# A change to a kernel

A Trainium2 kernel in raw Bass. Each change is traced through the code before it is run; then its result is given, and at the end why.

## The inputs

From the reference program:

~~~python
kernel_name = 'mk_conv_preact_d2_conv_nchw384_r2_38612b'
~~~

The reference program's inputs, by name, type and shape:

~~~text
x: float32 [4, 192, 32, 32]
L0_conv_ln_w: float32 [48]
L0_conv_ln_b: float32 [48]
L0_conv_w_qkv: float32 [80, 48]
L0_conv_bn1_g: float32 [80]
L0_conv_bn1_b: float32 [80]
L0_conv_bn1_m: float32 [80]
L0_conv_bn1_v: float32 [80]
L0_conv_w_proj: float32 [192, 192]
L0_conv_bn2_g: float32 [192]
L0_conv_bn2_b: float32 [192]
L0_conv_bn2_m: float32 [192]
L0_conv_bn2_v: float32 [192]
L1_conv_temperature: float32 [8, 1, 1]
L1_conv_qkv_w: float32 [576, 192]
L1_conv_proj_w: float32 [192, 192]
L1_conv_proj_b: float32 [192]
L1_conv_dw1_w: float32 [192, 192, 1, 1]
L1_conv_dw1_b: float32 [192]
L1_conv_dw2_w: float32 [192, 1, 3, 3]
L1_conv_dw2_b: float32 [192]
L1_conv_cp_in_w: float32 [32, 192, 1, 1]
L1_conv_cp_in_b: float32 [32]
L1_conv_ci1_w: float32 [32, 32, 1, 1]
L1_conv_ci1_b: float32 [32]
L1_conv_ci2a_w: float32 [32, 1, 3, 3]
L1_conv_ci2a_b: float32 [32]
L1_conv_ci2b_w: float32 [32, 1, 7, 7]
L1_conv_ci2b_b: float32 [32]
L1_conv_ci2c_w: float32 [32, 32, 1, 1]
L1_conv_ci2c_b: float32 [32]
L1_conv_cp_out_w: float32 [192, 32, 1, 1]
L1_conv_cp_out_b: float32 [192]
L1_conv_sp_in_w: float32 [96, 192, 1, 1]
L1_conv_sp_in_b: float32 [96]
L1_conv_sp_dw_w: float32 [96, 1, 3, 3]
L1_conv_sp_dw_b: float32 [96]
L1_conv_sp_out_w: float32 [192, 48, 1, 1]
L1_conv_sp_out_b: float32 [192]
~~~

## The kernel

This version passes the check below. Parts that the changes do not touch are left out, as marked.

~~~python
from contextlib import ExitStack
import numpy as np
import concourse.bass as bass
from concourse import mybir
F32 = mybir.dt.float32
F32R = mybir.dt.float32r
ALU = mybir.AluOpType
ACT = mybir.ActivationFunctionType
AX_X = mybir.AxisListType.X
B, C, HH, WW = 4, 192, 32, 32
N = HH * WW
P = 128
CH = C // 2
GROUP = C // 32
PD, QK = 48, 16
QKV = 2 * QK + PD
NKT = N // P
HB = N // 2
# ... lines 19 to 25 left out
SP2 = 64
SPN = SP2 + PD
# ... lines 28 to 50 left out
    at = {}
    for name, (parts, cols) in blocks.items():
        at[name] = (parts, start, cols)
# ... lines 54 to 61 left out
SLOT2, TURN2 = (0, 0, 0, 1), (0, 1, 2, 0)
# ... lines 63 to 67 left out
    def of(self, b):
        return self.sems[self.slot[b]]
class Tiles:
    pass
def build(nc, x, params, out):
    with ExitStack() as ctx:
# ... lines 74 to 86 left out
        def chain2(name, *counts):
            return chain(name, SLOT2, TURN2, counts)
# ... lines 89 to 166 left out
        def block1_tiles(i, on):
# ... lines 168 to 177 left out
            t.vt = sb(f"vt_{i}", [P, NKT, SP2], on=on)
# ... lines 179 to 217 left out
        def back_tiles(i):
            t = Tiles()
            t.th = sb(f"th_{i}", [P, 3, HB])
            t.gl = t.th[:].rearrange("p k n -> p (k n)")[0:SPN, 0:N]
            t.uu = sb(f"uu_{i}", [P, 3, HB])
            t.dd = sb(f"dd_{i}", [SPN, N])
# ... lines 224 to 232 left out
        def padded_tiles(i, t):
# ... lines 234 to 236 left out
            t.gmul = sb(f"gmul_{i}", [SPN, HB])
        one, back = [], []
        with ExitStack() as early:
            one.append(block1_tiles(0, early))
        front = front_tiles()
        back.append(back_tiles(0))
        with ExitStack() as early:
            one.append(block1_tiles(1, early))
        back.append(back_tiles(1))
        padded_tiles(1, back[1])
        padded_tiles(0, back[0])
        front.cpA = sb("cpA", [P, PW, PW])
        front.cpB = sb("cpB", [P, BH, PW])
        pair = [pair_tiles(i) for i in range(2)]
        score_ps = [(psR, psB), (psA, psB), (psA, psA), (psA, psA)]
        q_ps = [psR[:, 0:HB], psB[:, 0:HB], psO[:], psO[:]]
        k_ps = psA
        one[0].scoreT_ps, one[1].scoreT_ps = psR, psA
        cen_ps = [psR[:, 0:HB], psA[:, 0:HB], psR[:, 0:HB], psB[:, 0:HB]]
        norm_ps = [psR[:, HB:N], psO, psR[:, HB:N], psB[:, HB:N]]
        mean_ps = [psO[:, 24:48], psO, psS, psB[:, HB:N]]
        one[0].row_ps, one[1].row_ps = psR[:, HB:N], psO
        one[0].max_ps, one[1].max_ps = psR, psA
        one[0].den_ps, one[1].den_ps = psR[:, 0:HB], psA[:, 0:HB]
        one[0].y_ps, one[1].y_ps = psR, psA
        one[0].yB_ps, one[1].yB_ps = psS, psO
        one[0].gm_ps, one[1].gm_ps = psS, psO
        one[0].o_ps, one[1].o_ps = psS, psO
        back[0].R = [psR[:, 0:HB], psR[:, HB:N], psS[:]]
        back[1].R = [psA[:, 0:HB], psA[:, HB:N], psO[:]]
        TAIL = (2, 0, 1)
        s_w1, s_w2, s_w3 = sem("params1_loaded"), sem("params2_loaded"), sem("block2_params_loaded")
        s_vec = sem("channel_vectors_loaded")
        s_one = sem("slot1_constants")
        s_gm = sem("group_matrices_spread")
        s_zf = sem("front_borders_zeroed")
        s_zb = [sem(f"back_borders_zeroed_{i}") for i in range(2)]
        s_gav = sem("group_matrices_loaded")
        s_mem, s_fill = sem("vector_constants"), sem("pool_constants")
        s_isd = sem("setup_rsqrt")
        s_ln = sem("lnmat_ready")
        s_mark = sem("row_marks")
        s_xa0 = sem("first_image_half_normed")
        s_x0 = sem("first_image_attention_rows")
        s_hv, s_hp, s_hr = sem("first_rows_vector_steps"), sem("first_rows_means"), sem("first_rows_rstd")
        s_pe = sem("setup_products")
        s_su, s_su2 = sem("setup_vector_steps"), sem("setup2_vector_steps")
        x_in = [[sem(f"x_in_{h}_{b}") for h in range(2)] for b in range(B)]
        gav0, = chain1("group_products", 1)
        xc_s, var_s, rbp_s, qkp_s, mx_s, tm_s = chain1("block1_products", 1, 1, 1, 3, NKT, 1)
        st_s, = chain1("scores_t", NKT)
        pvd_s, dn_s, db_s, y_s, gav1 = chain1("attention_products", NKT, 1, 1, 1, 1)
        yb_s, = chain1("last_channels_out", 1)
        gst0, = chain1("channel_stats", 6)
        gmm0, = chain1("group_vector_steps", 4)
        pv_s, xn_s = chain1("norm_vector_steps", 1, 1)
        ql_s, vt_s, nm_s = chain1("block1_vector_steps", 2, 1, NKT + 3)
        dr_s, xo_s = chain1("attention_vector_steps", 1, 2)
        x2_s, = chain1("block1_out", 2)
        gst1, gmm1 = chain1("block1_out_stats", 6, 4)
        xa_s, sq_s, rb_s = chain1("norm_scalar_steps", 2, 1, 1)
        qk_s, qm_s, ex_s, oc_s = chain1("block1_scalar_steps", 2, 2, NKT, 1)
        xm_s, = chain1("relu_normed", 2)
        grr0, = chain1("group_rstd", 1)
        rT_s, = chain1("norm_rstd", 1)
        grr1, = chain1("block1_out_rstd", 1)
        gst, gav_s, gmm, grr = (gst0, gst1), (gav0, gav1), (gmm0, gmm1), (grr0, grr1)
        (xtp_s, gp_s, tup_s, sc_s, kn_s, kr_s, at_s, mp_s) = chainf("front_products", 3, 2, 2, 1, 1, 1, 1, 1)
        uh_s, = chainf("t_head_products", 1)
        tw_s, = chainf("t_weight_products", 1)
        (tt_s, cip_s, ca_s, cb_s, cm_s, ap_s, op_s) = chain2("back_products", 1, 1, 1, 1, 1, 1, 1)
        apb_s, = chain2("attended_last_channels", 1)
        opb_s, = chain2("proj2_last_channels", 1)
        (ge_s, prd_s, nrm_s, dk_s, sm_s, mae_s, mce_s) = chainf("front_vector_steps", 2, 1, 1, 2, 8, 1, 3)
        (tpc_s, ci_s, pr_s, g2_s, uu_s, zz_s, oo_s) = chain2("back_vector_steps", 2, 5, 1, 1, 3, 3, 3)
        (xte_s, tue_s, rk_s, se_s, ate_s, mte_s) = chainf("front_scalar_steps", 3, 2, 1, 2, 1, 4)
        (tpa_s, t4_s, ue_s, gt_s, ae_s) = chain2("back_scalar_steps", 2, 1, 4, 2, 3)
        rn_s, = chainf("inverse_norms", 1)
        tpd_s, = chain2("t_shifted_copies", 32)
        ud_s, = chain2("ci2a_shifted_copies", 48)
        X_s, = chainf("normed2", 2)
        c1_s, = chainf("conv1_products", 2)
        spi_s, spo_s = chain2("spatial_products", 2, 2)
        cv_s, = chainf("conv2_steps", 16)
        dv_s, gu_s = chain2("spatial_vector_steps", 8, 2)
        ce_s, = chainf("conv1_padded", 5)
        cf_s, = chainf("conv2_first_tap", 2)
        spe_s, df_s, gl_s, th_s = chain2("spatial_scalar_steps", 2, 1, 2, 3)
        s_out = [sem(f"out_stored_{b}") for b in range(B)]
        bn1 = par("bn1")
        b_dw2, b_cp, b_pr = vec[:, :, 0:1], vec[:, :, 2:3], vec[:, :, 3:4]
        g2v, b2v, m2v, v2v = (vec[:, :, k] for k in range(4, 8))
        def wide(t):
            return t[:, 0:2, :].rearrange("p n c -> p (n c)")
        def rows(n):
            return slice(n * CB, (n + 1) * CB)
        def packed(g):
            return slice(g * SP2, g * SP2 + 2 + 3 * QK)
        def thirds(t):
            return t.rearrange("p (g r) -> p g r", g=2)[:, :, 2:2 + 3 * QK].rearrange("p g (j c) -> p g j c", j=3)
        n_vec, n_w3 = 16 * 4, 16 * 12
        n_zf, n_zb = 12, 9
        block = ctx.enter_context(nc.Block())
        @block.sync
        def _(sp):
            def twice(src):
                return src.unsqueeze(0).broadcast_to([2] + list(src.shape))
            def blocks_of(dst, name, w, done):
                src = dram(name)
                sp.dma_start(dst[0:CH, 0, :], src[0:CH, 0:w]).then_inc(done, 16)
                sp.dma_start(dst[CH:P, 0, :], src[0:P - CH, w:2 * w]).then_inc(done, 16)
                sp.dma_start(dst[:, 1, :], twice(src[P - CH:CH, w:2 * w])).then_inc(done, 16)
            def load_x(b):
                xb = x[b].rearrange("h c n -> (h c) n")
                lo = 0 if b else PD
                sp.dma_start(wide(xs[b])[lo:P, :], xb[lo:P, :]).then_inc(x_in[b][0], 16)
                for n in range(2):
                    sp.dma_start(xs[b][rows(n), 2, :], xb[P:C, n * HB:(n + 1) * HB]).then_inc(x_in[b][1], 16)
            def load_x0_rows():
                sp.dma_start(wide(xs[0])[0:PD, :], x[0].rearrange("h c n -> (h c) n")[0:PD, :]).then_inc(s_x0, 16)
            def load_params1():
                sp.dma_start(wt[:, 0:N1], params[:, 0:N1]).then_inc(s_w1, 16)
            def load_blocks():
                blocks_of(wq, "wqkT", 2 * C, s_w3)
                blocks_of(wspi, "w_spi", SPN, s_w3)
                blocks_of(wpr, "w_pr", C, s_w3)
            def load_biases():
                bias = dram("row_dw1_b")[CH:CH + 1, :].rearrange("o c -> c o")
                sp.dma_start(bdw1[:, 0:1], bias[0:P, :]).then_inc(s_w3, 16)
                sp.dma_start(bdw1[:, 1:2], twice(bias[P:C, :])).then_inc(s_w3, 16)
                bias = dram("row_cp_in_b")[CH:CH + 1, :].rearrange("o c -> c o")
                sp.dma_start(bcp[:],
                             bias.unsqueeze(0).broadcast_to([4, C6, 1])).then_inc(s_w3, 16)
            def shift_t(c):
                tp = back[SLOT2[c]].tp
                sp.wait_ge(*tpa_s(c, 2))
                sp.wait_ge(*tpc_s(c, 2))
                for j in (1, 2):
                    lo, hi = PW, PW * (1 + HH)
                    sp.dma_start(tp[j * C6:(j + 1) * C6, lo - j:hi - j], tp[0:C6, lo:hi]).then_inc(tpd_s.of(c), 16)
            def shift_u(c):
                up = back[SLOT2[c]].up
                sp.wait_ge(*ue_s(c, 4))
                for j in (1, 2, 3):
                    lo, hi = UW * 9, UW * (9 + HH)
                    sp.dma_start(up[j * C6:(j + 1) * C6, lo - 3 * j:hi - 3 * j],
                                 up[0:C6, lo:hi]).then_inc(ud_s.of(c), 16)
            def store(c):
                ob = out[c].rearrange("h c n -> (h c) n")
                for n in range(2):
                    sp.wait_ge(*oo_s(c, n + 1))
                    sp.dma_start(ob[0:P, n * HB:(n + 1) * HB], xs[c][:, n, :]).then_inc(s_out[c], 16)
                sp.wait_ge(*oo_s(c, 3))
                for n in range(2):
                    sp.dma_start(ob[P:C, n * HB:(n + 1) * HB], xs[c][rows(n), 2, :]).then_inc(s_out[c], 16)
            load_x0_rows()
            load_params1()
            load_x(0)
            load_x(1)
            sp.dma_start(wt[:, N1:N2], params[:, N1:N2]).then_inc(s_w2, 16)
            load_blocks()
            for i in range(2, B):
                load_x(i)
            load_biases()
            shift_t(0)
# ... lines 402 to 415 left out
        def _(pe):
            mm = nc.tensor.matmul
            def columns(o, w, x, start=True, stop=True):
                half = o.shape[0] // 2
                for j in range(2):
                    p = slice(j * half, (j + 1) * half) if o.shape[0] == P else slice(j * SP2, min((j + 1) * SP2, o.shape[0]))
# ... lines 422 to 451 left out
            def setup2_proj():
                pe.wait_ge(s_su2, 6)
                wp = par2("wproj")
                for h in range(2):
                    o = slice(HB + h * CH, HB + (h + 1) * CH)
                    mm(psA[:, o], wp[:, h, 0:P], dinv2[:, h, :], start=True, stop=True)
                for n in range(2):
                    for h in range(2):
                        o = slice(HB + C + h * CH, HB + C + (h + 1) * CH)
# ... lines 461 to 498 left out
            def spread(src, ps):
                for t in range(4):
                    for n in range(2):
                        last = mm(ps[rows(n), t * P:(t + 1) * P],
                                  src[:, 2 * t + n:2 * t + n + 1].broadcast_to([P, SP2]), ident,
# ... lines 504 to 509 left out
            def q_product(b):
# ... lines 511 to 517 left out
                for n in range(2):
                    p = slice(n * SP2, n * SP2 + PD)
                    last = mm(q_ps[b][rows(n), :], qw[p, rows(n)], s.xn[p, :], start=True, stop=True)
                last.then_inc(qkp_s.of(b), 1)
            def k_product(b):
# ... lines 523 to 526 left out
                for n in range(2):
                    p = slice(n * SP2, n * SP2 + PD)
# ... lines 529 to 541 left out
            def score_rows(b, j):
# ... lines 543 to 549 left out
                o = slice((j // 2) * P, (j // 2 + 1) * P)
# ... lines 551 to 561 left out
            def max_rows(b):
                s = one[SLOT1[b]]
                pe.wait_ge(*nm_s(b, NKT + 3))
                for t in range(4):
                    for g in range(2):
                        last = mm(s.max_ps[g * SP2:g * SP2 + 2, t * P:(t + 1) * P], s.nmr[:, 4 * g + t, :].bitcast(F32), ident,
# ... lines 568 to 784 left out
            def sp_out_a(c):
                t = back[SLOT2[c]]
                pe.wait_ge(*gu_s(c, 2))
                for n in range(2):
                    p = slice(n * SP2, n * SP2 + PD)
                    last = columns(t.R[1 + n], par2("w_spo")[p, n, 0:P], t.gmul[p, :])
                last.then_inc(spo_s.of(c), 1)
            def sp_out_b(c):
                t = back[SLOT2[c]]
                pe.wait_ge(*th_s(c, 1))
                columns(t.R[1], wspoB[:].rearrange("p n c -> p (n c)"), t.gmul[:]).then_inc(spo_s.of(c), 1)
# ... lines 796 to 1193 left out
        def _(dve):
# ... lines 1195 to 1208 left out
            def group_matrices():
# ... lines 1210 to 1215 left out
                for n in range(2):
                    for j in range(2):
                        o = slice(n * CB + j * a, n * CB + (j + 1) * a)
                        i = slice((j + 1) * a, (j + 2) * a)
# ... lines 1220 to 1223 left out
            def setup_qkv():
# ... lines 1225 to 1229 left out
                for n in range(2):
                    v.tensor_scalar(wl[:, n, n * SP2:n * SP2 + PD], psA[0:QKV, 0:PD], inv1[:, 0:1], None, ALU.mult)
# ... lines 1232 to 1238 left out
            def setup_weights():
# ... lines 1240 to 1246 left out
                for n, p in enumerate((slice(0, SP2), slice(SP2, SPN + 1))):
# ... lines 1248 to 1370 left out
            def normed1_half():
# ... lines 1372 to 1374 left out
                v.tensor_scalar(s.xa[SP2:SPN, :], xs[0][0:PD, 1, :], h.gr[:], h.gb[:],
# ... lines 1376 to 1428 left out
            def attn_relu(b):
# ... lines 1430 to 1432 left out
                for n in range(2):
                    p = slice(n * SP2, n * SP2 + PD)
# ... lines 1435 to 1465 left out
                                    ALU.mult).then_inc(dk_s.of(c), 1)
                v.tensor_tensor(front.rq[:], front.rn[:, 0:2], par("temp"), ALU.mult).then_inc(sm_s.of(c), 1)
            def scaled_scores(c):
                dve.wait_ge(*kr_s(c, 1))
                dve.wait_ge(*sm_s(c, 1))
                for h in range(2):
                    v.scalar_tensor_tensor(front.sc[:, h, :], front.F[1][0:CH, h * CH:(h + 1) * CH], front.rq[:, h:h + 1],
                                           par("mask"), ALU.mult, ALU.add).then_inc(sm_s.of(c), 1)
                dve.wait_ge(*sm_s(c, 3))
                v.tensor_reduce(front.smx[:], front.sc[:], AX_X, ALU.max, negate=True).then_inc(sm_s.of(c), 1)
            def softmax_divide(c):
                dve.wait_ge(*se_s(c, 2))
                v.reciprocal(front.srec[:], front.ssum[:]).then_inc(sm_s.of(c), 1)
                dve.wait_ge(*sm_s(c, 5))
                v.tensor_tensor(front.wcs[:], par2("wcpT"), front.srec[:].unsqueeze(2).broadcast_to([CH, 2, C6]),
                                ALU.mult).then_inc(sm_s.of(c), 1)
                for h in range(2):
                    v.tensor_scalar(front.ds[:, h, :], ident[0:CH, 0:CH], front.srec[:, h:h + 1], None,
                                    ALU.mult).then_inc(sm_s.of(c), 1)
            def copy_uw(c):
                dve.wait_ge(*uh_s(c, 1))
                v.tensor_copy(front.uw[:], front.F[0][0:CH, 0:2 * C6].rearrange("p (h c) -> p h c", h=2)).then_inc(mae_s.of(c), 1)
            def copy_wmc(c):
                dve.wait_ge(*tw_s(c, 1))
                o = front.F[0][:, 2 * C6:4 * C6]
                v.tensor_copy(pair[c % 2].wmc[:, 0, :], o[:, 0:C6]).then_inc(mce_s.of(c), 1)
                for n in range(2):
                    v.tensor_copy(pair[c % 2].wmc[rows(n), 1 + n, :], o[rows(n), C6:2 * C6]).then_inc(mce_s.of(c), 1)
            def pad_t(c):
                t = back[SLOT2[c]]
                dve.wait_ge(*tt_s(c, 1))
                img = t.tp[:].rearrange("p (y x) -> p y x", x=PW)
                for q in (2, 3):
                    p = slice(q * C6, (q + 1) * C6)
                    v.tensor_scalar(img[0:C6, 1 + 8 * q:9 + 8 * q, 1:1 + WW],
                                    t.R[0][p, 0:QB].rearrange("p (y x) -> p y x", x=WW), bcp[p, 0:1], None,
                                    ALU.add).then_inc(tpc_s.of(c), 1)
            def ci1_scale(c):
                t = back[SLOT2[c]]
                dve.wait_ge(*cip_s(c, 1))
                v.tensor_scalar(t.ci1[:, 2:3], t.R[0][:, 0:1], 1.0 / N, par("b_ci1"), ALU.mult, ALU.add).then_inc(ci_s.of(c), 1)
            def ci1_weights(c):
                t = back[SLOT2[c]]
                dve.wait_ge(s_mem, 5)
                dve.wait_ge(*ci_s(c, 1))
                v.tensor_scalar(t.ci1[:, 0:2], parity[:], t.ci1[:, 2:3], None, ALU.mult).then_inc(ci_s.of(c), 1)
                dve.wait_ge(*ci_s(c, 2))
                for k in (2, 0, 1):
                    v.tensor_scalar(t.wco[:, k, :], par("wcoT"), t.ci1[:, k:k + 1], None,
                                    ALU.mult).then_inc(ci_s.of(c), 1)
            def channel_product(c):
                t = back[SLOT2[c]]
                dve.wait_ge(*cb_s(c, 1))
                v.scalar_tensor_tensor(t.pr4[:], t.R[0][:, 0:QB], bci2[:, 0:1], t.t4[:], ALU.add, ALU.mult,
                                       accum_out=t.psm[:]).then_inc(pr_s.of(c), 1)
            def gate_one(c):
                t = back[SLOT2[c]]
                dve.wait_ge(*gt_s(c, 2))
                v.tensor_scalar(t.gate2[:], t.gate[:], 1.0, None, ALU.add).then_inc(g2_s.of(c), 1)
            def conv2(c, k):
                tap, blk = k // 2 + 1, k % 2
                dy, dx = divmod(tap, 3)
                if tap > 1:
                    dve.wait_ge(*cv_s(c, k - 1))
                else:
                    dve.wait_ge(*cf_s(c, blk + 1))
                acc = (wide(pair[c % 2].cx), pair[c % 2].cx[:, 2, :])[blk].rearrange("p (y x) -> p y x", x=WW)
                img = (front.cpA[:, dy:dy + HH, dx:dx + WW], front.cpB[:, dy:dy + HH // 2, dx:dx + WW])[blk]
                v.scalar_tensor_tensor(acc, img, dw2w[:, blk, tap:tap + 1], acc, ALU.mult, ALU.add).then_inc(cv_s.of(c), 1)
            def sp_conv(c, k):
                t = back[SLOT2[c]]
                tap = k + 1
                dy, dx = divmod(tap, 3)
                if tap > 1:
                    dve.wait_ge(*dv_s(c, k))
                else:
                    dve.wait_ge(*df_s(c, 1))
# ... lines 1543 to 1554 stand in the diff
                dve.wait_ge(*th_s(c, k + 1))
                v.scalar_tensor_tensor(t.uu[:, k, :], t.th[:, k, :], 1.0, t.uu[:, k, :],
                                       ALU.add, ALU.mult).then_inc(uu_s.of(c), 1)
            def merge(c, k):
                t = back[SLOT2[c]]
                if k == 0:
                    dve.wait_ge(*g2_s(c, 1))
                dve.wait_ge(*uu_s(c, k + 1))
                v.scalar_tensor_tensor(t.uu[:, k, :], pair[c % 2].cx[:, k, :], t.gate2[:, k // 2:k // 2 + 1], t.uu[:, k, :],
                                       ALU.mult, ALU.add).then_inc(zz_s.of(c), 1)
            def result(c, k):
                t = back[SLOT2[c]]
                dve.wait_ge(*(op_s, opb_s)[k // 2](c, 1))
                v.scalar_tensor_tensor(xs[c][:, k, :], t.R[TAIL[k]], b_pr[:, k // 2, :], xs[c][:, k, :],
                                       ALU.add, ALU.add).then_inc(oo_s.of(c), 1)
            setup_zeros()
            first_stats(0)
            first_stats(1)
            setup_ln()
            first_moments()
            group_matrices()
            channel_stats(0, 0, 0)
            channel_stats(0, 0, 1)
            first_group()
            first_shift()
            normed1_half()
            channel_stats(0, 0, 2)
            moments(0, 0)
            setup_qkv()
            channel_stats(0, 1, 0)
            channel_stats(0, 1, 1)
            setup_marks()
            pixel_var(0)
            channel_stats(0, 1, 2)
            moments(0, 1)
            group_stats(0, 0)
            group_stats(0, 1)
            setup_weights()
            setup2_a()
            layer_norm(0)
            setup_bias()
            setup_slot1()
            q_low(0)
            k_low(0)
            v_copy(0)
            setup2_b()
            group_shift(0, 1)
            channel_stats(0, 2, 0)
            group_shift(0, 0)
            row_max(0, 0)
            row_max(0, 1)
            row_max(0, 2)
            row_max(0, 3)
            row_max(0, 4)
            row_max(0, 5)
            pixel_var(1)
            row_max(0, 6)
            row_max(0, 7)
            split_max(0)
            setup2_c()
            layer_norm(1)
            setup2_d()
            channel_stats(0, 2, 1)
            channel_stats(0, 2, 2)
            q_low(1)
            k_low(1)
            moments(0, 2)
            v_copy(1)
            row_max(1, 0)
            row_max(1, 1)
            channel_stats(0, 3, 0)
            row_max(1, 2)
            row_max(1, 3)
            row_max(1, 4)
            row_max(1, 5)
            channel_stats(0, 3, 1)
            row_max(1, 6)
# ... lines 1632 to 1638 left out
            channel_stats(1, 0, 0)
            channel_stats(1, 0, 1)
            block1_out(0, 1)
            channel_stats(1, 0, 2)
            moments(1, 0)
            group_stats(1, 0)
            group_shift(1, 0)
            normed(0)
            group_stats(0, 2)
            group_shift(0, 2)
            inverse_denominators(1)
            conv2(0, 0)
            attn_relu(1)
            conv2(0, 1)
            conv2(0, 2)
            conv2(0, 3)
            conv2(0, 4)
            conv2(0, 5)
            conv2(0, 6)
            block1_out(1, 0)
            block1_out(1, 1)
            channel_stats(1, 1, 0)
            pixel_var(2)
            channel_stats(1, 1, 1)
            conv2(0, 7)
            conv2(0, 8)
            conv2(0, 9)
            channel_stats(1, 1, 2)
            gram_copy(0, 0)
            moments(1, 1)
            gram_copy(0, 1)
            conv2(0, 10)
            conv2(0, 11)
            conv2(0, 12)
            times_w(0)
            group_stats(1, 1)
            layer_norm(2)
            clamp_norms(0)
            conv2(0, 13)
            conv2(0, 14)
            inverse_norms(0)
            conv2(0, 15)
            scaled_scores(0)
            moments(0, 3)
            group_shift(1, 1)
            softmax_divide(0)
            copy_uw(0)
            q_low(2)
            k_low(2)
            copy_wmc(0)
            normed(1)
            pad_t(0)
            v_copy(2)
            row_max(2, 0)
            ci1_scale(0)
            row_max(2, 1)
            ci1_weights(0)
            row_max(2, 2)
            row_max(2, 3)
            row_max(2, 4)
            row_max(2, 5)
            sp_conv(0, 0)
            gram_copy(1, 0)
            gram_copy(1, 1)
            row_max(2, 6)
            row_max(2, 7)
            split_max(2)
            sp_conv(0, 1)
            sp_conv(0, 2)
            sp_conv(0, 3)
            sp_conv(0, 4)
            sp_conv(0, 5)
            sp_conv(0, 6)
            conv2(1, 0)
            conv2(1, 1)
            conv2(1, 2)
# ... lines 1715 to 1722 stand in the diff
            conv2(1, 6)
            conv2(1, 7)
            channel_product(0)
            inverse_norms(1)
            scaled_scores(1)
            conv2(1, 8)
            conv2(1, 9)
            conv2(1, 10)
            softmax_divide(1)
            inverse_denominators(2)
            conv2(1, 11)
            copy_uw(1)
            conv2(1, 12)
            gate_one(0)
            attn_relu(2)
            conv2(1, 13)
            conv2(1, 14)
            gate_attended(0, 0)
            gate_attended(0, 1)
            copy_wmc(1)
            gate_attended(0, 2)
            merge(0, 0)
            merge(0, 1)
            merge(0, 2)
            conv2(1, 15)
            group_stats(0, 3)
            block1_out(2, 0)
            group_shift(0, 3)
            block1_out(2, 1)
            result(0, 0)
            result(0, 1)
            result(0, 2)
            channel_stats(1, 2, 0)
            channel_stats(1, 2, 1)
            channel_stats(1, 2, 2)
            pixel_var(3)
            moments(1, 2)
            group_stats(1, 2)
            pad_t(1)
            ci1_scale(1)
            group_shift(1, 2)
            layer_norm(3)
            normed(2)
            ci1_weights(1)
            sp_conv(1, 0)
            sp_conv(1, 1)
            q_low(3)
            sp_conv(1, 2)
            sp_conv(1, 3)
            sp_conv(1, 4)
            sp_conv(1, 5)
            sp_conv(1, 6)
            k_low(3)
            v_copy(3)
            gram_copy(2, 0)
# ... lines 1778 to 1790 stand in the diff
            row_max(3, 6)
            row_max(3, 7)
            split_max(3)
            conv2(2, 1)
            conv2(2, 2)
            conv2(2, 3)
            conv2(2, 4)
            conv2(2, 5)
            conv2(2, 6)
            conv2(2, 7)
            conv2(2, 8)
            clamp_norms(2)
            gate_one(1)
            gate_attended(1, 0)
            conv2(2, 9)
            conv2(2, 10)
            conv2(2, 11)
            conv2(2, 12)
            gate_attended(1, 1)
            conv2(2, 13)
            conv2(2, 14)
            conv2(2, 15)
            inverse_norms(2)
            gate_attended(1, 2)
            merge(1, 0)
            merge(1, 1)
            merge(1, 2)
            scaled_scores(2)
            inverse_denominators(3)
            attn_relu(3)
            result(1, 0)
            result(1, 1)
            softmax_divide(2)
            result(1, 2)
            block1_out(3, 0)
            channel_stats(1, 3, 0)
            block1_out(3, 1)
            channel_stats(1, 3, 1)
            channel_stats(1, 3, 2)
            moments(1, 3)
            copy_uw(2)
            group_stats(1, 3)
            copy_wmc(2)
            group_shift(1, 3)
            normed(3)
            pad_t(2)
            sp_conv(2, 0)
            sp_conv(2, 1)
            ci1_scale(2)
            sp_conv(2, 2)
            sp_conv(2, 3)
            conv2(3, 0)
            sp_conv(2, 4)
            conv2(3, 1)
            sp_conv(2, 5)
            conv2(3, 2)
            sp_conv(2, 6)
            conv2(3, 3)
            gram_copy(3, 0)
            sp_conv(2, 7)
            gram_copy(3, 1)
            conv2(3, 4)
            conv2(3, 5)
            conv2(3, 6)
            conv2(3, 7)
            conv2(3, 8)
            conv2(3, 9)
# ... lines 1858 to 1865 stand in the diff
            conv2(3, 14)
            inverse_norms(3)
            conv2(3, 15)
            scaled_scores(3)
            softmax_divide(3)
            copy_uw(3)
            copy_wmc(3)
            ci1_weights(2)
            channel_product(2)
            pad_t(3)
            ci1_scale(3)
            sp_conv(3, 0)
            ci1_weights(3)
            sp_conv(3, 1)
            sp_conv(3, 2)
            gate_one(2)
            sp_conv(3, 3)
            sp_conv(3, 4)
            sp_conv(3, 5)
# ... lines 1885 to 1892 stand in the diff
            gate_attended(2, 2)
            merge(2, 0)
            merge(2, 1)
            merge(2, 2)
            gate_attended(3, 0)
            gate_attended(3, 1)
            gate_attended(3, 2)
            merge(3, 0)
            merge(3, 1)
            result(2, 0)
            merge(3, 2)
            result(2, 1)
            result(2, 2)
            result(3, 0)
            result(3, 1)
            result(3, 2)
        @block.scalar
        def _(act):
            a = nc.scalar.activation
            ID = ACT.Identity
            def load_small():
                act.wait_ge(s_mem, 1)
                act.dma_start(gav[0:CH, 0, 0, 0:CH], dram("gavg")[0:CH, 0:CH]).then_inc(s_gav, 16)
                off, cols = AT["wdw2"][1], 18 + VECS
                act.dma_start(rawa[0:CH, :], params[0:CH, off:off + cols]).then_inc(s_vec, 16)
                act.dma_start(rawa[CH:P, :], params[0:P - CH, off:off + cols]).then_inc(s_vec, 16)
                act.dma_start(rawb[:], params[P - CH:CH, off:off + cols].unsqueeze(0).broadcast_to([2, CB, cols])).then_inc(s_vec, 16)
                act.dma_start(bn2h[:].rearrange("p f h -> p (f h)"), dram("bn2")[0:CH, :]).then_inc(s_vec, 16)
            def setup_ln():
                act.wait_ge(s_w1, 16)
                a(lnmat[:, PD:PD + 1], par("ln_b"), ID).then_inc(s_ln, 1)
            def zero(o, done):
                one_col = ident[0:o.shape[0], 0:1]
                for _ in o.shape[2:]:
                    one_col = one_col.unsqueeze(1)
                a(o, one_col.broadcast_to(list(o.shape)), ID, scale=0.0).then_inc(done, 1)
            def zero_front(k):
                e = PW - 1
                if k == 0:
                    act.wait_ge(s_w1, 16)
                zero((front.cpA[:, 0:PW:e, :], front.cpA[:, 1:e, 0:PW:e],
                      front.cpB[:, 0:BH:BH - 1, :], front.cpB[:, 1:BH - 1, 0:PW:e],
                      pair[0].wmtB[:, P:2 * P], pair[1].wmtB[:, P:2 * P], pair[0].wmc[:], pair[1].wmc[:],
                      front.att[:, 2 * CH:], front.tu[:, :, 2 * C:], front.st[:, 2 * CH:], front.sx[:, 2 * CH:])[k], s_zf)
            def zero_back(i, k):
                t = back[i]
                tp = t.tp[:].rearrange("p (y x) -> p y x", x=PW)
                up = t.up[:].rearrange("p (y x) -> p y x", x=UW)
                e, far = PW - 1, UW - 9
                if i and k == 0:
                    act.wait_ge(*x2_s(B - 1, 2))
                zero((tp[:, 0:PW:e, :], tp[:, 1:e, 0:PW:e],
                      up[:, 0:9, :], up[:, far:UW, :], up[:, 9:far, 0:9], up[:, 9:far, far:UW],
                      t.spp[:, 0:PW:e, :], t.spp[:, 1:e, 0:PW:e], t.gmul[:])[k], s_zb[i])
            def normed1(b):
                s, g = one[SLOT1[b]], stats[0][b]
                if b == 0:
                    act.wait_ge(s_mem, 4)
                    act.wait_ge(s_hv, 9)
                    a(s.xa[0:PD, :], xs[0][0:PD, 0, :], ID, bias=h.gb[:], scale=h.gr[:]).then_inc(xa_s.of(0), 2)
                    return
                if b == 1:
                    act.wait_ge(s_one, 1)
                act.wait_ge(*gmm[0](b, 4))
                for n in range(2):
                    a(s.xa[n * SP2:n * SP2 + PD, :], xs[b][0:PD, n, :], ID, bias=g.gb[0:PD, 0:1],
                      scale=g.gr[0:PD, 0:1]).then_inc(xa_s.of(b), 1)
            def squares(b):
                s = one[SLOT1[b]]
                act.wait_ge(*xc_s(b, 1))
                a(s.sq[:], cen_ps[b][0:SPN, :], ACT.Square).then_inc(sq_s.of(b), 1)
            def relu_normed(b, k):
                s, g = one[SLOT1[b]], stats[0][b]
                act.wait_ge(*gmm[0](b, 4))
                if TURN1[b]:
                    act.wait_ge(*x2_s(b - 1, 2))
                o, i = ((wide(s.xm), wide(xs[b])), (s.xm[:, 2, :], xs[b][:, 2, :]))[k]
# ... lines 1970 to 1984 left out
            def max_copy(b):
                s = one[SLOT1[b]]
                act.wait_ge(*tm_s(b, 1))
                for g in range(2):
                    a(s.qs[g * SP2:g * SP2 + 2, :], s.max_ps[g * SP2:g * SP2 + 2, 0:HB], ACT.Copy).then_inc(qm_s.of(b), 1)
# ... lines 1990 to 2054 left out
            def pad_t(c):
# ... lines 2056 to 2058 left out
                for q in range(2):
                    p = slice(q * C6, (q + 1) * C6)
# ... lines 2061 to 2088 left out
            def sp_first(c):
                t = back[SLOT2[c]]
                act.wait_ge(*spe_s(c, 2))
                a(t.dd[:].rearrange("p (y x) -> p y x", x=WW), t.spp[:, 0:HH, 0:WW], ID, bias=par("b_spdw"),
                  scale=par("w_spdw")[:, 0:1]).then_inc(df_s.of(c), 1)
            def gelu(c, n):
                t = back[SLOT2[c]]
                act.wait_ge(*dv_s(c, 8))
                a(t.gl[SP2:SPN, n * HB:(n + 1) * HB], t.dd[0:PD, n * HB:(n + 1) * HB], ACT.Gelu).then_inc(gl_s.of(c), 1)
# ... lines 2098 to 2283 left out
            pad_conv1(3, 2)
            conv2_first(3, 1)
            copy_xT(3, 0)
            copy_xT(3, 1)
            copy_xT(3, 2)
            zero_back(1, 2)
            pad_ci2a(2)
            copy_tu(3, 0)
            zero_back(1, 3)
            zero_back(1, 4)
            zero_back(1, 5)
            zero_back(1, 6)
            zero_back(1, 7)
            copy_tu(3, 1)
            zero_back(1, 8)
            gelu(2, 0)
            gelu(2, 1)
            spatial_tanh(2, 0)
            spatial_tanh(2, 1)
            copy_scores(3)
            head_exps(3)
            copy_attT(3)
            copy_wmt(3)
            channel_gate(2)
            pad_t(3)
            copy_t(3)
            pad_sp(3, 0)
            pad_sp(3, 1)
            sp_first(3)
            pad_ci2a(3)
            spatial_tanh(2, 2)
            attended_bias(2, 0)
            gelu(3, 0)
            gelu(3, 1)
            spatial_tanh(3, 0)
            spatial_tanh(3, 1)
            attended_bias(2, 1)
            channel_gate(3)
            spatial_tanh(3, 2)
            attended_bias(2, 2)
            attended_bias(3, 0)
            attended_bias(3, 1)
            attended_bias(3, 2)
        @block.gpsimd
        def _(pool):
            g = nc.gpsimd
            def rsqrt(dst, src):
                n = src.shape[-1]
                return g.tensor_tensor(dst, src, mhalf[0:src.shape[0], 0:n], ALU.pow)
            def setup_ln():
                g.memset(mhalf[:], -0.5).then_inc(s_fill, 1)
                pool.wait_ge(s_fill, 3)
                pool.wait_ge(s_su, 1)
                rsqrt(isd1[:], var1[:]).then_inc(s_isd, 1)
            def setup_fill():
                for i in range(2):
                    last = g.memset(one[i].xn[:], 1.0)
                last.then_inc(s_fill, 1)
                for tile in (wp2B, wc1B, wphB):
                    last = g.memset(tile[:, P:2 * P], 0.0)
                last.then_inc(s_fill, 1)
            def setup2():
                pool.wait_ge(s_su2, 2)
                rsqrt(isd2[:], var2[:]).then_inc(s_isd, 1)
                rsqrt(isd2v[:], var2v[:]).then_inc(s_isd, 1)
            def first_rstd():
                pool.wait_ge(s_fill, 3)
                pool.wait_ge(s_hv, 8)
                rsqrt(h.gr[:], h.gvar[:]).then_inc(s_hr, 1)
            def group_rstd(i, b):
                s = stats[i][b]
                pool.wait_ge(*gmm[i](b, 3))
                rsqrt(s.gr[:], s.gvar[:]).then_inc(grr[i].of(b), 1)
            def pixel_rstd(b):
                s = one[SLOT1[b]]
                pool.wait_ge(*pv_s(b, 1))
                rsqrt(s.rT[:], s.pv8[:]).then_inc(rT_s.of(b), 1)
# ... lines 2361 to 2366 stand in the diff
            pixel_rstd(0)
            group_rstd(0, 1)
            setup2()
            group_rstd(0, 0)
            pixel_rstd(1)
            group_rstd(1, 0)
            group_rstd(0, 2)
# ... lines 2374 to 2386 stand in the diff
    same_head = (k[:, None] // HD) == (k[None, :] // HD)
    center, mean_rows = np.zeros((SPN, SPN)), np.zeros((SPN, 2))
    pick_den, pick_one = np.zeros((SPN + 1, 2)), np.zeros((SPN + 1, 1))
    pick_one[SPN] = 1.0
    for n in range(2):
        rows = slice(n * SP2, n * SP2 + PD)
        center[rows, rows] = np.eye(PD) - 1.0 / PD
        mean_rows[rows, n] = 1.0 / PD
        pick_den[n * SP2 + PD, n] = 1.0
    return {
        "ident": np.eye(P), "gavg": same_group / (4 * GROUP), "center": center,
        "mean_rows": mean_rows, "ones": np.ones((P, CH)), "pick_den": pick_den, "pick_one": pick_one,
        "mask": np.where(same_head, 0.0, MASKED),
    }
def pack(p):
    f = {k: np.asarray(v) for k, v in p.items()}
    l0 = {k[8:]: v for k, v in f.items() if k.startswith("L0_conv_")}
    l1 = {k[8:]: v for k, v in f.items() if k.startswith("L1_conv_")}
    def halves(m):
        return m.reshape(2, CH, -1).transpose(1, 0, 2).reshape(CH, -1)
    def split_sp(m):
        o = np.zeros(m.shape[:-1] + (SPN,), np.float32)
        o[..., 0:PD], o[..., SP2:SPN] = m[..., 0:PD], m[..., PD:2 * PD]
        return o
    w2a = l1["ci2a_w"][:, 0]
    w_ci2a = np.zeros((3, C6, 3, C6), np.float32)
    for ch in range(C6):
        w_ci2a[:, ch, :, ch] = w2a[ch].T
    w_ci2b = np.zeros((4, C6, 7, 2), np.float32)
    for dx in range(7):
        w_ci2b[dx % 4, :, :, dx // 4] = l1["ci2b_w"][:, 0, :, dx]
    w_spo = np.zeros((SPN, 2, C), np.float32)
    for n in range(2):
        w_spo[n * SP2:n * SP2 + PD, n] = l1["sp_out_w"][:, :, 0, 0].T
    ci2cT = l1["ci2c_w"][:, :, 0, 0].T
    blocks = {
        **constants(),
        "ln_w": l0["ln_w"][:, None], "ln_b": l0["ln_b"][:, None], "wqkvT": l0["w_qkv"].T,
        "bn1": np.stack([l0[f"bn1_{k}"] for k in "gbmv"], 1),
        "wproj": halves(l0["w_proj"]),
        "bn2": np.concatenate([halves(l0[f"bn2_{k}"][:, None]) for k in "gbmv"], 1),
        "wqkT": halves(l1["qkv_w"][0:2 * C].T), "wv": halves(l1["qkv_w"][2 * C:]),
        "wdw1T": halves(l1["dw1_w"][:, :, 0, 0].T), "wcpT": halves(l1["cp_in_w"][:, :, 0, 0].T),
        "wdw2": halves(l1["dw2_w"].reshape(C, 9)), "bdw2": halves(l1["dw2_b"][:, None]),
        "temp": halves(np.repeat(l1["temperature"].reshape(-1), HD)[:, None]),
        "w_ci1": np.tile(l1["ci1_w"][:, :, 0, 0].T, (4, 4)), "b_ci1": np.tile(l1["ci1_b"], 4)[:, None],
        "w_ci2a": w_ci2a.reshape(CH, 3 * C6), "b_ci2a": np.tile(l1["ci2a_b"], 4)[:, None],
        "ci2cT": np.tile(ci2cT, (4, 1)), "w_ci2b": w_ci2b.reshape(P, 14),
        "ci2cT_rep": np.tile(ci2cT, (1, 4)), "b_ci2b": l1["ci2b_b"][:, None],
        "b_ci2c": np.tile(l1["ci2c_b"], 4)[:, None], "wcoT": np.tile(l1["cp_out_w"][:, :, 0, 0].T, (4, 1)),
        "half_biases": np.concatenate([halves(l1["sp_out_b"][:, None]), halves(l1["cp_out_b"][:, None])], 1),
        "w_spi": split_sp(halves(l1["sp_in_w"][:, :, 0, 0].T).reshape(CH, 2, 2 * PD)).reshape(CH, -1),
        "b_spi": split_sp(l1["sp_in_b"])[:, None], "w_spdw": split_sp(l1["sp_dw_w"].reshape(2 * PD, 9).T).T,
        "b_spdw": split_sp(l1["sp_dw_b"])[:, None], "w_spo": w_spo.reshape(SPN, 2 * C),
        "w_pr": halves(l1["proj_w"].T), "b_pr": halves(l1["proj_b"][:, None]),
    }
    out = np.zeros((P, NW), np.float32)
    for name, (parts, off, cols) in AT.items():
        if name.startswith("row_"):
            out[CH, off:off + cols] = l1[name[4:]]
        else:
            out[0:parts, off:off + cols] = blocks[name]
    return out
def kernel(**inputs):
    import concourse.bacc as bacc
    from concourse.bass_utils import run_bass_kernel_spmd
    x = np.ascontiguousarray(np.asarray(inputs["x"]).reshape(B, 2, CH, N))
    params = pack({k: v for k, v in inputs.items() if k != "x"})
    nc = bacc.Bacc("TRN2", target_bir_lowering=False, num_devices=1)
    x_ap = nc.dram_tensor("x_dram", x.shape, F32, kind="ExternalInput").ap()
    p_ap = nc.dram_tensor("params_dram", params.shape, F32, kind="ExternalInput").ap()
    o_ap = nc.dram_tensor("out_dram", x.shape, F32, kind="ExternalOutput").ap()
    build(nc, x_ap, p_ap, o_ap)
    r = run_bass_kernel_spmd(nc, [{"x_dram": x, "params_dram": params}], core_ids=[0])
    return r.results[0]["out_dram"].reshape(B, C, HH, WW)
~~~

## The check

Each version is built for the chip and then run in the instruction-level simulator with its race detector on. The run must end, and the outputs must be finite and agree with the reference within bounds. A version can fail by a data race, a semaphore race, a deadlock, NaN or inf, wrong values, a read of memory that it has not written, or a refusal by the build. The simulator fills memory that was never written with NaN and refuses most reads of bytes that still belong to an earlier tile. The race detector takes semaphore waits and drains, with what follows from them, as order. Queue order serves between TensorE's matmuls and transposes, except in the row-tile case below; on another engine it does not order a compute instruction's write after an earlier compute instruction's read, whatever the distance. It also counts as data races, when nothing orders them, two engines on one PSUM bank and 32-partition quadrant, reads included; two matmuls from different row tiles of one tiling mode into one bank and quadrant; and two Pool instructions in which different Q7 cores both read or both write the same 16 partitions, the cores being counted from each operand's start partition. A wait on an engine's compute instruction covers its earlier compute instructions. Most reads of SBUF or PSUM bytes last written under another tensor's name are refused, padding included.

## Change 1, to the kernel above

~~~diff
--- before.py
+++ after.py
@@ -1543,12 +1543,6 @@
                 acc = t.dd[:].rearrange("p (y x) -> p y x", x=WW)
                 v.scalar_tensor_tensor(acc, t.spp[:, dy:dy + HH, dx:dx + WW], par("w_spdw")[:, tap:tap + 1], acc,
                                        ALU.mult, ALU.add).then_inc(dv_s.of(c), 1)
-            def gelu_product(c, n):
-                t = back[SLOT2[c]]
-                dve.wait_ge(*gl_s(c, n + 1))
-                px = slice(n * HB, (n + 1) * HB)
-                v.tensor_tensor(t.gmul[n * SP2:n * SP2 + PD, :], t.gl[SP2:SPN, px], t.dd[SP2:SPN, px],
-                                ALU.mult).then_inc(gu_s.of(c), 1)
             def gate_attended(c, k):
                 t = back[SLOT2[c]]
                 dve.wait_ge(*ae_s(c, k + 1))
@@ -1715,8 +1709,6 @@
             times_w(1)
             sp_conv(0, 7)
             conv2(1, 3)
-            gelu_product(0, 0)
-            gelu_product(0, 1)
             conv2(1, 4)
             clamp_norms(1)
             conv2(1, 5)
@@ -1778,13 +1770,11 @@
             sp_conv(1, 7)
             row_max(3, 0)
             gram_copy(2, 1)
-            gelu_product(1, 0)
             row_max(3, 1)
             row_max(3, 2)
             row_max(3, 3)
             conv2(2, 0)
             row_max(3, 4)
-            gelu_product(1, 1)
             channel_product(1)
             row_max(3, 5)
             times_w(2)
@@ -1858,8 +1848,6 @@
             times_w(3)
             conv2(3, 10)
             clamp_norms(3)
-            gelu_product(2, 0)
-            gelu_product(2, 1)
             conv2(3, 11)
             conv2(3, 12)
             conv2(3, 13)
@@ -1885,8 +1873,6 @@
             sp_conv(3, 6)
             sp_conv(3, 7)
             gate_attended(2, 0)
-            gelu_product(3, 0)
-            gelu_product(3, 1)
             channel_product(3)
             gate_attended(2, 1)
             gate_one(3)
@@ -2361,6 +2347,13 @@
             def inverse_norms(c):
                 pool.wait_ge(*nrm_s(c, 1))
                 rsqrt(front.rn[:], front.nrm[:]).then_inc(rn_s.of(c), 1)
+            def gelu_product(c, n):
+                t = back[SLOT2[c]]
+                pool.wait_ge(*dv_s(c, 8))
+                pool.wait_ge(*gl_s(c, n + 1))
+                px = slice(n * HB, (n + 1) * HB)
+                g.tensor_tensor(t.gmul[n * SP2:n * SP2 + PD, :], t.gl[SP2:SPN, px], t.dd[SP2:SPN, px],
+                                ALU.mult).then_inc(gu_s.of(c), 1)
             setup_fill()
             setup_ln()
             first_rstd()
@@ -2374,13 +2367,21 @@
             pixel_rstd(2)
             group_rstd(1, 1)
             inverse_norms(0)
+            gelu_product(0, 0)
+            gelu_product(0, 1)
             inverse_norms(1)
             group_rstd(0, 3)
             pixel_rstd(3)
             group_rstd(1, 2)
+            gelu_product(1, 0)
+            gelu_product(1, 1)
             inverse_norms(2)
             group_rstd(1, 3)
+            gelu_product(2, 0)
+            gelu_product(2, 1)
             inverse_norms(3)
+            gelu_product(3, 0)
+            gelu_product(3, 1)
 def constants():
     k = np.arange(CH)
     same_group = (k[:, None] // GROUP) == (k[None, :] // GROUP)
~~~

### Trace

1. The hunks in order.
- Hunk 1 removes the VectorE `gelu_product`: wait on `gl_s`, reads of `t.gl`, `t.dd`, write of `t.gmul`, increment of `gu_s`.
- Hunks 2 to 5 remove its eight calls from the VectorE order (c = 0, 1, 2, 3).
- Hunk 6 defines `gelu_product` on Pool with `g.tensor_tensor`, the same operands, and an added wait `dv_s(c, 8)`.
- Hunk 7 places the eight calls in the Pool order, each pair (c, 0), (c, 1) back to back.

2. Operands. PD = 48, SP2 = 64, SPN = 112, HB = 512. `gl` is a view of `th`; `th`, `dd` and `gmul` come from `sb`, so no PSUM operand reaches Pool. All are fp32 and the op is `ALU.mult`.
- n = 0: writes `gmul[0:48]`, reads `gl[64:112, 0:512]` and `dd[64:112, 0:512]`.
- n = 1: writes `gmul[64:112]`, reads `gl[64:112, 512:1024]` and `dd[64:112, 512:1024]`.
For n = 0 the output starts at partition 0 and the inputs at 64. The builder's treatment of that on Pool is not printed, and the Trainium skill does not say whether it is refused; a refusal stays a possibility.

3. Producers. `dd` is last written by `sp_conv(c, 7)`, the eighth `dv_s` increment; `pool.wait_ge(*dv_s(c, 8))` covers it. `gl[64:112, n*HB:...]` is written by `gelu(c, n)`, covered by `gl_s(c, n + 1)`. Both reads follow their writes.

4. Consumers. `sp_out_a` waits `gu_s(c, 2)` before reading `gmul`, and the count is still two per image. `th`, aliased with `gl`, is rewritten by `spatial_tanh`, whose body is left out. For slot 0 reuse (c = 0, 1, 2), `sp_first(c+1)` overwrites `dd`. The chain to it runs through `spe_s`, whose lines are left out, so that order cannot be confirmed here.

5. Semaphore counts. `dv_s, gu_s = chain2("spatial_vector_steps", 8, 2)`: one semaphore per slot, 10 per turn. For c = 0, VectorE brings it to 8 and Pool to 9 and 10. For c = 1 the values are 11 to 18, then 19 and 20; c = 2 ends at 30; c = 3 starts fresh on slot 1. Does a second incrementing engine make a wait ambiguous? Pool increments only after `dv_s(c, 8)`, so 9 and 10 come from Pool alone. The first increment of turn 1, in `sp_conv(1, 0)`, used to follow the products by VectorE queue order. It now follows them through `result(0, k)`, which needs `op_s`, behind `sp_out_a(0)` and its wait `gu_s(0, 2)` on the TensorE queue. The TensorE order is left out, but `merge` and `gate_attended` wait on `th_s`, which points the same way. A semaphore race looks unlikely.

6. Deadlock. Pool blocks at `gelu_product(0, 0)` until `sp_conv(0, 7)`. Pool work queued behind it is `inverse_norms(1)` and later, and VectorE's `inverse_norms(1)` stands after `sp_conv(0, 7)`. For c = 1, Pool's `pixel_rstd(3)` and `group_rstd(1, 2)` precede the products, and VectorE needs them at `layer_norm(3)` and `group_shift(1, 2)`, before `sp_conv(1, 7)`. For c = 2, `group_rstd(1, 3)` precedes, and `sp_conv(2, 7)` comes before VectorE's `inverse_norms(3)`; on ScalarE `gelu(2, 1)` precedes `copy_scores(3)`. For c = 3 nothing follows on Pool. The printed lines form no cycle.

7. Neighbours on Pool. The Trainium skill, GPSIMD Engine Reference, states that consecutive Pool instructions are not a barrier between Q7 cores, each serving 16 partitions. Does anything order (c, 0) and (c, 1)? The second waits on `dv_s(c, 8)` and `gl_s(c, 2)`, neither of which follows from the first; no wait on `gu_s(c, 1)` exists. Counting cores from each operand's start:
- reads: both start at 64, so cores 0, 1, 2 take 64–79, 80–95, 96–111 in both. Same cores, no conflict.
- writes: n = 0 covers 0–47 with cores 0 to 2; n = 1 covers 64–111 with cores 0 to 2. The partitions are disjoint, so the pair itself is clean.

8. The other Pool neighbours are the `rsqrt` calls. `inverse_norms(0)` directly precedes `gelu_product(0, 0)`. It writes `front.rn[:]` and reads `front.nrm[:]` and `mhalf` from partition 0; `rn` pairs with `rq`, used over CH = 96 partitions. Partitions 64–95 are then read by cores 4 and 5 there, but by cores 0 and 1 in the product. The check counts different cores reading the same 16 partitions as a race unless ordered. Is it ordered before? Pool waits on `dv_s(0, 8)`, after VectorE's `inverse_norms(0)`, which presumably waits `rn_s` (body partly left out): probably closed. After: `inverse_norms(1)` waits only `nrm_s(1, 1)`, from `clamp_norms(1)`. With the products removed, VectorE has no printed wait on `gu_s` or on anything behind it before `clamp_norms(1)`. So `gelu_product(0, 1)` (cores 0, 1 reading 64–95, writing `gmul[64:96]`) and `inverse_norms(1)` (cores 4, 5 on the same partitions) are unordered. The rule as stated names partitions, not bytes.

9. Weighing. Operands, producers, counts and queue order hold as far as printed. The unordered Pool pair of step 8 exists on every schedule and falls under the stated core rule, first at c = 0. A build refusal of the offset output is possible but unsupported. The forecast is a data race.

Verdict before the run: it fails with a data race (chance of passing: 20 in 100).

### Result

The version failed with a data race.

~~~text
RaceCondition: Serialization hazard (Pool instruction with Q7 core 0 reading SBUF partitions 64-79 then Pool instruction with Q7 core 4 reading SBUF partitions 64-79): the earlier instruction is Pool instruction #26 and engine Pool is only synchronized with Pool instructions through #24 when the current instruction issues; two Q7 cores both reading, or both writing, the same 16 SBUF partitions at the same time can corrupt data and hang the Pool engine (seen on trn2 hardware). Make the Pool engine wait for the earlier instruction's completion before it issues the current one.
Earlier instruction:
I-3503 :  PL TensorTensor wait:S[spatial_scalar_steps_0]>=5 out=[dt.float32@gmul_0_set+32768:[[512, 48], [1, 512]]] in=[dt.float32@th_0_set+98816:[[1536, 48], [1, 512]], dt.float32@dd_0_set+66048:[[1024, 48], [1, 512]]] op=AluOpType.mult  update:S[spatial_vector_steps_0]++1
Current instruction:
I-3505 :  PL TensorTensor wait:S[front_vector_steps_0]>=22 out=[dt.float32@rn_set:[[4, 96], [1, 4]]] in=[dt.float32@nrm_set:[[4, 96], [1, 4]], dt.float32@mhalf_set:[[8, 96], [1, 4]]] op=AluOpType.pow  update:S[inverse_norms_0]++1
~~~

## Trying a fix

Step 8 found it: instruction #26, `gelu_product(0, 1)`, core 0, and `inverse_norms(1)`, core 4, both read partitions 64-79, with Pool synchronized only through #24. `inverse_norms(3)` repeats it. The patch gives every `inverse_norms(c)` with c > 0 a wait for the preceding image's second product, `gu_s(c - 1, 2)`.

~~~diff
--- before.py
+++ after.py
@@ -2346,4 +2346,6 @@
                 rsqrt(s.rT[:], s.pv8[:]).then_inc(rT_s.of(b), 1)
             def inverse_norms(c):
+                if c:
+                    pool.wait_ge(*gu_s(c - 1, 2))
                 pool.wait_ge(*nrm_s(c, 1))
                 rsqrt(front.rn[:], front.nrm[:]).then_inc(rn_s.of(c), 1)
~~~

The count `gu_s(c - 1, 2)` is reached only when both products have completed, so all three following `rsqrt` calls are ordered. The products need nothing queued behind them on Pool, so no cycle appears, and the next turn's first `dv_s` increment comes after VectorE's `inverse_norms`, likely behind this wait. The remaining risk is a left-out TensorE or ScalarE order that relied on VectorE raising `gu_s`. A pass is more likely than not. Chance of passing: 76 in 100.

The patched version passed the check.

The pass confirms that the waits for the earlier image's second product close the reported hazard in the simulator; the patched version was not run on a chip. The patch cures the fault and gives up the overlap of those products with the next image's `rsqrt`. "`inverse_norms(3)` repeats it" rests on left-out TensorE and ScalarE lines: no run tested that wait alone.

## Why change 1 failed

The check's Pool rule decides the case: different Q7 cores, counted from each operand's start, must not read the same 16 partitions unordered, even where no byte is shared. The `rsqrt` waited on `nrm_s`, which does not follow from `gu_s`. Before the change the product ran on VectorE, and the printed `rsqrt` calls took whole tiles, likely all from partition 0. The message reports corruption and hangs on trn2.

The trace in hindsight. Step 8 decided it, naming the pair, the cores and the missing order.

Step 5 holds one false claim: "`merge` and `gate_attended` wait on `th_s`". Of the two, `gate_attended` does; `merge` waits on `g2_s` and `uu_s`. Step 4's range for `sp_first(c+1)` is also wrong at c = 2: image 3 is in slot 1, so slot 0's `dd` is overwritten after c = 0 and c = 1.

The refusal doubt of steps 2 and 9 is settled: the build accepted the output at partition 0 with inputs at 64. Step 8 guessed that `inverse_norms(0)` was ordered; "synchronized with Pool instructions through #24" likely confirms it, two before #26.

Steps 4 and 5 rested on left-out ScalarE and TensorE lines. The patched version passed with the shared semaphore kept, so its counts hold there. That does not prove step 5's own chain through TensorE, since the new wait likely also stands before the next turn's first increment.

To carry over. When an op moves onto Pool, count the Q7 cores from each operand's start for it and for the Pool instructions before and after it. Where different cores both read or both write the same 16 partitions, look for a wait that covers the earlier instruction's completion, directly or through waits on other engines.
